# Two transformer layers: rotary attention, gated FFN, capped attention, channel mixing

A Trainium2 kernel in Tile, and a series of changes to it. Each change is traced through the code, then its result is given.

The kernel takes `NB` batches of 512 tokens by 256 features through two layers: rotary attention with a gated feed-forward block, then tanh-capped attention with a token-shifted channel-mixing block. Operands of the projections are split into high and low `F32R` parts, and `mm3` lets TensorE sum three products per block into PSUM banks, which ScalarE and VectorE empty while GpSimd masks, rounds and normalises. Each layer is a set of Python generators that `weave` interleaves step by step, so several batches and head groups are in flight together. Tiles come from tagged pools with a fixed number of slots per tag; the dependencies between accesses to a tile, and the release of its slot after the last access, order the engines. Split weights and the activations in `xmid` reach the second layer through DRAM tiles.

## The inputs

The reference program's inputs, by name, type and shape:

~~~text
L0_attn_x: float32 [8, 512, 256]
L0_attn_Wq: float32 [256, 256]
L0_attn_bq: float32 [256]
L0_attn_Wk: float32 [256, 256]
L0_attn_bk: float32 [256]
L0_attn_Wv: float32 [256, 256]
L0_attn_bv: float32 [256]
L0_attn_Wo: float32 [256, 256]
L0_attn_bo: float32 [256]
L0_ffn_w_gate: int32 [768, 256]
L0_ffn_w_up: int32 [768, 256]
L0_ffn_w_down: int32 [256, 768]
L1_attn_Wq: float32 [1024, 256]
L1_attn_Wk: float32 [1024, 256]
L1_attn_Wv: float32 [1024, 256]
L1_attn_Wo: float32 [256, 1024]
L1_ffn_W_r: float32 [256, 256]
L1_ffn_W_k: float32 [256, 256]
L1_ffn_W_v: float32 [256, 256]
L1_ffn_mu_r: float32 [256]
L1_ffn_mu_k: float32 [256]
~~~

## The kernel

This version passes the check below.

~~~python
from contextlib import ExitStack
import numpy as np
import concourse.bass as bass
import concourse.tile as tile
from concourse import mybir
from concourse.masks import make_identity
from concourse._compat import with_exitstack
F32 = mybir.dt.float32
F32R = mybir.dt.float32r
BF16 = mybir.dt.bfloat16
I32 = mybir.dt.int32
AF = mybir.ActivationFunctionType
ALU = mybir.AluOpType
AX = mybir.AxisListType
PSUM = bass.MemoryType.PSUM
DRAM = bass.MemoryType.DRAM
P = 128
T = 512
D = 256
NT = T // P
EPS = 1e-5
NEG = -1.0e30
CHUNKS = ((0,), (3, 1), (2,))
LB, LS, LV, LA, LP = 2, 3, 3, 4, 5
def weave(*tasks):
    live = [[0, n, i, g] for i, (n, g) in enumerate(tasks)]
    while live:
        live.sort(key=lambda t: (t[0] / t[1], t[2]))
        try:
            next(live[0][3])
            live[0][0] += 1
        except StopIteration:
            live.pop(0)
def pieces(gen, k, total):
    n = -(-total // k)
    def part(last):
        i = 0
        for _ in gen:
            i += 1
            yield
            if i == n and not last:
                return
    return [(n, part(i == k - 1)) for i in range(k)]
def chain(*gens):
    for g in gens:
        yield from g
@with_exitstack
def sandwich(ctx: ExitStack, tc: tile.TileContext, a, out, NB):
    nc = tc.nc
    const = ctx.enter_context(tc.tile_pool(name="const", bufs=1))
    dram = ctx.enter_context(tc.tile_pool(name="dram", bufs=1, space=DRAM))
    def f32(ap):
        return ap.bitcast(F32)
    ident = const.tile([P, P], F32, name="ident")
    make_identity(nc, ident)
    identb = const.tile([P, P], BF16, name="identb")
    nc.vector.tensor_copy(identb, ident)
    maskf = const.tile([P, P], F32, name="maskf")
    nc.gpsimd.memset(maskf, 0.0)
    nc.gpsimd.affine_select(maskf, maskf, pattern=[[-1, P]], compare_op=ALU.is_ge, fill=NEG,
                            base=0, channel_multiplier=1)
    maskb = const.tile([P, P], BF16, name="maskb")
    nc.vector.tensor_copy(maskb, maskf)
    mhalf = const.tile([P, NT], F32, name="mhalf")
    nc.gpsimd.memset(mhalf, -0.5)
    xmid = [dram.tile([T, D], F32, name=f"xmid{b}") for b in range(NB)]
    def rnd(dst, src):
        nc.gpsimd.tensor_scalar(dst, src, 1.0, 0.0, op0=ALU.mult, op1=ALU.add)
    def sub(dst, x, hi):
        nc.vector.tensor_tensor(dst, x, f32(hi), op=ALU.subtract)
    def tok(p):
        return p.rearrange("p (t d) -> p t d", d=D)
    def load_x(wk, src, name, bufs):
        x = wk.tile([P, NT, D], F32, tag="x", name=name, bufs=bufs)
        nc.sync.dma_start(x, src.rearrange("(t p) d -> p t d", p=P))
        return x
    def layernorm(wk, src, dst):
        st = wk.tile([P, NT, 6], F32, tag="lnst", name="lnst", bufs=3)
        mv = wk.tile([P, NT, 2], F32, tag="lnmv", name="lnmv", bufs=3)
        rs = wk.tile([P, NT], F32, tag="lnrs", name="lnrs", bufs=3)
        for t in range(NT):
            nc.vector.bn_stats(st[:, t, :], src[:, t, :])
        for t in range(NT):
            nc.vector.bn_aggr(mv[:, t, :], st[:, t, :])
        nc.gpsimd.tensor_scalar(rs, mv[:, :, 1], EPS, 0.0, op0=ALU.add, op1=ALU.add)
        nc.gpsimd.tensor_tensor(rs, rs, mhalf, op=ALU.pow)
        nm = wk.tile([P, NT], F32, tag="lnnm", name="lnnm", bufs=3)
        nc.vector.scalar_tensor_tensor(nm, mv[:, :, 0], -1.0, rs, op0=ALU.mult, op1=ALU.mult)
        for t in range(NT):
            nc.gpsimd.tensor_scalar(dst[:, t, :], src[:, t, :], rs[:, t:t + 1], nm[:, t:t + 1],
                                    op0=ALU.mult, op1=ALU.add)
    def mm3(out_, terms):
        n = len(terms)
        for i, (s, m) in enumerate(terms):
            nc.tensor.matmul(out_, s, m, start=(i == 0), stop=(i == n - 1))
    def terms_T(W, w, X):
        (Wh, Wl), (Xh, Xl) = W, X
        r = []
        for c in range(Wh.shape[1]):
            r += [(Wh[:, c, w], Xh[:, c, :]), (Wh[:, c, w], Xl[:, c, :]), (Wl[:, c, w], Xh[:, c, :])]
        return r
    def terms_tok(W, w, X, t):
        (Wh, Wl), (Xh, Xl) = W, X
        k = slice(t * P, (t + 1) * P)
        r = []
        for c in range(Wh.shape[1]):
            r += [(Xh[:, c, k], Wh[:, c, w]), (Xh[:, c, k], Wl[:, c, w]), (Xl[:, c, k], Wh[:, c, w])]
        return r
    ALLD = slice(0, D)
    def split_chunk(stage, hi, lo, src, dequant):
        n = hi.shape[-1]
        if dequant is None:
            w = stage.tile([P, 512], F32, tag="wst", name="wst", bufs=2)
            nc.sync.dma_start(w[:, :n], src)
        else:
            wi = stage.tile([P, 512], I32, tag="wsi", name="wsi", bufs=2)
            nc.sync.dma_start(wi[:, :n], src)
            w = stage.tile([P, 512], F32, tag="wst", name="wst", bufs=2)
            nc.gpsimd.tensor_scalar(w[:, :n], wi[:, :n], dequant, 0.0, op0=ALU.mult, op1=ALU.add)
        nc.scalar.activation(hi, w[:, :n], AF.Copy)
        sub(lo, w[:, :n], hi)
    def resident(pool, stage, name, shape, src, dequant=None):
        hi = pool.tile(shape, F32R, name=name + "_h", bufs=1)
        lo = pool.tile(shape, F32R, name=name + "_l", bufs=1)
        for c in range(shape[1]):
            for n0 in range(0, shape[2], 512):
                cols = slice(n0, min(n0 + 512, shape[2]))
                split_chunk(stage, hi[:, c, cols], lo[:, c, cols], src[:, c, cols], dequant)
        return hi, lo
    def causal(pt, kbs):
        g, n = pt.shape[1], len(kbs)
        ap = pt[:, :, 0:n * P].rearrange("p g (k c) -> p g k c", c=P)
        nc.gpsimd.affine_select(ap, ap, pattern=[[0, g], [0, n], [1, P]], compare_op=ALU.is_ge, fill=0.0,
                                base=0, channel_multiplier=-1)
    def make_helpers(wk, ps, nmm):
        def bank(tag, bufs, name):
            return ps.tile([P, 512], F32, tag=tag, name=name, bufs=bufs)
        def mmb(name):
            return bank("mm", nmm, name)
        def transposed(xn):
            for c in range(2):
                pt = mmb("ptr")
                for t in range(NT):
                    nc.tensor.transpose(pt[:, t * P:(t + 1) * P], xn[:, t, c * P:(c + 1) * P], ident)
                yield c, pt
        def split_T(xn, tag):
            h = wk.tile([P, 2, T], F32R, tag=tag + "h", name=tag + "h", bufs=1)
            l = wk.tile([P, 2, T], F32R, tag=tag + "l", name=tag + "l", bufs=1)
            for c, pt in transposed(xn):
                nc.scalar.activation(h[:, c, :], pt, AF.Copy)
                sub(l[:, c, :], pt, h[:, c, :])
            return h, l
        return bank, mmb, transposed, split_T
    pre = {}
    def prepare(stage, name, src, piece):
        C, N = src.shape[1], src.shape[2]
        res = []
        for c0, c1, n0, n1 in piece:
            d = dram.tile([P, 2, c1 - c0, n1 - n0], F32, name=f"{name}_{c0}_{n0}")
            for c in range(c0, c1):
                for m in range(n0, n1, 512):
                    w = min(512, n1 - m)
                    hl = stage.tile([P, 2, 512], F32R, tag="phl", name="phl", bufs=2)
                    split_chunk(stage, hl[:, 0, :w], hl[:, 1, :w], src[:, c, m:m + w], None)
                    nc.sync.dma_start(d[:, :, c - c0, m - n0:m - n0 + w], f32(hl[:, :, :w]))
                    yield
            res.append(d)
        pre[name] = res
    wff = [dram.tile([P, 2, 768], F32, name=f"wff{f}") for f in range(6)]
    def prepare_ffn(stage):
        for k, (n, sc) in enumerate((("wg", 1.0), ("wu", 1.0), ("wd", 0.5))):
            src = a[n]
            for i in range(3):
                wi = stage.tile([P, 512], I32, tag="wsi", name="wsi", bufs=2)
                if k < 2:
                    nc.sync.dma_start(wi.rearrange("p (c n) -> p c n", c=2), src[:, :, 256 * i:256 * i + 256])
                else:
                    nc.sync.dma_start(wi.rearrange("p (c n) -> p c n", c=2), src[:, 2 * i:2 * i + 2, :])
                w = stage.tile([P, 512], F32, tag="wst", name="wst", bufs=2)
                nc.gpsimd.tensor_scalar(w, wi, 1.0 / 127.0, sc, op0=ALU.mult, op1=ALU.mult)
                hl = stage.tile([P, 2, 512], F32R, tag="phl", name="phl", bufs=2)
                nc.scalar.activation(hl[:, 0, :], w, AF.Copy)
                sub(hl[:, 1, :], w, hl[:, 0, :])
                for j in range(2):
                    d = wff[2 * i + j][:, :, 256 * k:256 * k + 256]
                    if k < 2:
                        for c in range(2):
                            nc.sync.dma_start(d[:, :, c * P:c * P + P], f32(hl[:, :, 256 * c + 128 * j:256 * c + 128 * j + 128]))
                    else:
                        nc.sync.dma_start(d, f32(hl[:, :, 256 * j:256 * j + 256]))
                yield
    def prepare_all(stage):
        yield from prepare(stage, "wq1", a["wq1"], [(0, 2, 0, 1024)])
        yield from prepare(stage, "wk1", a["wk1"], [(0, 2, 0, 1024)])
        yield from prepare(stage, "wv1", a["wv1"], [(0, 2, 256 * i, 256 * i + 256) for i in range(4)])
        yield from prepare(stage, "wo1", a["wo1"], [(0, 4, 0, D), (4, 8, 0, D)])
        for n in ("wr", "wkk", "wvv"):
            yield from prepare(stage, n, a[n], [(0, 2, 0, D)])
    with ExitStack() as c1:
        wp = c1.enter_context(tc.tile_pool(name="w0", bufs=1))
        stage = c1.enter_context(tc.tile_pool(name="s0", bufs=2))
        wk = c1.enter_context(tc.tile_pool(name="k0", bufs=2))
        ps = c1.enter_context(tc.tile_pool(name="ps0", bufs=1, space=PSUM))
        bank, mmb, transposed, split_T = make_helpers(wk, ps, 3)
        xs = {}
        xs[0] = load_x(wk, a["x"][0], "x0", 4)
        Wq = resident(wp, stage, "wq0", [P, 2, D], a["wq0"])
        Wk = resident(wp, stage, "wk0", [P, 2, D], a["wk0"])
        bqk = wp.tile([P, 2, 2], F32, name="bqk")
        nc.sync.dma_start(bqk, a["bqk"])
        cos = wp.tile([P, 1, T], F32, name="cos")
        sin = wp.tile([P, 1, T], F32, name="sin")
        nc.sync.dma_start(cos[:, 0, :], a["cos"])
        nc.sync.dma_start(sin[:, 0, :], a["sin"])
        Wv = resident(wp, stage, "wv0", [P, 2, D], a["wv0"])
        def bias_rows(name):
            s = stage.tile([1, D], F32, tag="bst", name="bst", bufs=1)
            nc.sync.dma_start(s, a[name])
            h = stage.tile([1, D], F32R, tag="bsh", name="bsh", bufs=1)
            l = stage.tile([1, D], F32R, tag="bsl", name="bsl", bufs=1)
            nc.vector.tensor_copy(h, s)
            sub(l, s, h)
            r = wp.tile([2, D], F32R, name=name)
            nc.sync.dma_start(f32(r[0:1, :]), f32(h))
            nc.sync.dma_start(f32(r[1:2, :]), f32(l))
            return r
        bv, bo = bias_rows("bv"), bias_rows("bo")
        Wo = resident(wp, stage, "wo0", [P, 2, D], a["wo0"])
        onesf = wk.tile([P, T], F32, tag="yu", name="onesf")[:2, :]
        nc.gpsimd.memset(onesf, 1.0)
        one2 = wp.tile([2, P], F32R, name="one2")
        nc.vector.tensor_copy(one2, onesf[:, :P])
        ST = [wp.tile([P, 4, 2, T], F32R, name=f"st{i}") for i in range(2)]
        for i in range(2):
            for h in range(2):
                for s in range(4):
                    nc.sync.dma_start(f32(ST[i][64 * h + 48:64 * h + 50, s, 1, :]), onesf)
        V0 = [wp.tile([P, NT, 288], F32, name=f"v0_{i}") for i in range(2)]
        for i in range(2):
            nc.gpsimd.memset(V0[i], 1.0)
        zd = [dram.tile([3, P, 2, T], F32, name=f"zd{i}") for i in range(3)]
        X, ytok = {}, {}
        def sP(b):
            if b not in xs:
                xs[b] = load_x(wk, a["x"][b], f"x{b}", 4)
            yield
            xn = wk.tile([P, NT, D], F32, tag="xn", name="xn", bufs=1)
            layernorm(wk, xs[b], xn)
            X[b] = split_T(xn, "xa")
            yield
        def sV(b):
            for g in range(2):
                p = mmb("pv")
                for j in range(2):
                    mm3(p[:, j * D:(j + 1) * D], terms_tok(Wv, ALLD, X[b], 2 * g + j) + [(one2, bv)])
                    yield
                nc.vector.tensor_copy(V0[b % 2][:, 2 * g:2 * g + 2, 0:272].rearrange("p t (h d) -> p t h d", d=17)[:, :, :, 0:16],
                                      p.rearrange("p (t h d) -> p t h d", t=2, d=16))
        def sA(b, u):
            z = wk.tile([P, 2, T], F32, tag="z", name="z", bufs=1)
            for i, W in enumerate((Wq, Wk)):
                p = mmb("pq")
                mm3(p, terms_T(W, slice(u * P, u * P + P), X[b]))
                nc.scalar.activation(z[:, i, :], p, AF.Identity, bias=bqk[:, i, u:u + 1])
                yield
            zr = wk.tile([P, 2, T], F32, tag="zr", name="zr", bufs=1)
            zp = z.rearrange("(i two) q t -> i two q t", two=2)
            zrp = zr.rearrange("(i two) q t -> i two q t", two=2)
            nc.sync.dma_start(zrp[:, 0], zp[:, 1])
            nc.sync.dma_start(zrp[:, 1], zp[:, 0])
            nc.vector.tensor_tensor(z, z, cos.to_broadcast([P, 2, T]), op=ALU.mult)
            nc.gpsimd.tensor_tensor(zr, zr, sin.to_broadcast([P, 2, T]), op=ALU.mult)
            nc.vector.tensor_tensor(z, z, zr, op=ALU.add)
            yield
            Z = wk.tile([P, 4, T], F32R, tag="Z", name="Z", bufs=1)
            rnd(Z[:, 1:3, :], z)
            sub(Z[:, 0:4:3, :], z, Z[:, 1:3, :])
            for c, k in enumerate((slice(1, 3), slice(1, 4, 2), slice(0, 3, 2))):
                nc.sync.dma_start(zd[(2 * b + u) % 3][c], f32(Z[:, k]))
            yield
        def sS(b, u, h):
            S = ST[u]
            src = zd[(2 * b + u) % 3].rearrange("c (s h r) k t -> c h r s (k t)", h=2, r=16)
            for c in range(3):
                d = 64 * h + 16 * c
                nc.sync.dma_start(f32(S[d:d + 16]).rearrange("r s k t -> r s (k t)"), src[c, h])
                yield
        def sB(b, u, h):
            S, r = ST[u], 64 * h
            mx = wk.tile([P, NT, 4], F32, tag="mx", name="mx")
            for qb, g in ((3, 1), (2, 1), (1, 2), (0, 4)):
                n = (qb + 1) * P
                for s0 in range(0, 4, g):
                    p = bank("sc", 3, "psS")
                    for i in range(g):
                        s = s0 + i
                        nc.tensor.matmul(p[:, i * n:(i + 1) * n], S[r:r + 48, s, 0, qb * P:n], S[r:r + 48, s, 1, :n],
                                         start=True, stop=False)
                        nc.tensor.matmul(p[:, i * n + qb * P:(i + 1) * n], identb, maskb, start=False, stop=True)
                    nc.vector.tensor_reduce(mx[:, qb, s0:s0 + g], p[:, :g * n].rearrange("p (g n) -> p g n", n=n),
                                            AX.X, ALU.max)
                    yield
            nm = wk.tile([P, NT, 4, 2], F32R, tag="nm", name="nm")
            nc.vector.tensor_scalar(nm[:, :, :, 0], mx, -1.0, 0.0, op0=ALU.mult, op1=ALU.add)
            nc.vector.scalar_tensor_tensor(nm[:, :, :, 1], mx, -1.0, f32(nm[:, :, :, 0]),
                                           op0=ALU.mult, op1=ALU.subtract)
            pm = mmb("pm")
            for qb in range(NT):
                nc.tensor.transpose(pm[:8, qb * P:(qb + 1) * P], f32(nm[:, qb]).rearrange("p s i -> p (s i)"), ident)
            mr = wk.tile([8, T], F32R, tag="mr", name="mr", bufs=1)
            nc.scalar.activation(mr, pm[:8, :], AF.Copy)
            for s in range(4):
                nc.sync.dma_start(f32(S[r + 48:r + 50, s, 0, :]), f32(mr[2 * s:2 * s + 2, :]))
            yield
        def sC(b, u, h):
            S, r = ST[u], 64 * h
            pav = bank("av", 2, "pav")
            for kbs in CHUNKS:
                W = sum(T - kb * P for kb in kbs)
                pt = wk.tile([P, 4, W], F32, tag="pt", name="pt", bufs=3)
                for s in range(4):
                    p = bank("sc", 3, "psT")
                    o = 0
                    for kb in kbs:
                        n = T - kb * P
                        nc.tensor.matmul(p[:, o:o + n], S[r:r + 50, s, 1, kb * P:(kb + 1) * P],
                                         S[r:r + 50, s, 0, kb * P:], start=True, stop=True)
                        o += n
                    nc.scalar.activation(pt[:, s, :], p[:, :W], AF.Exp, scale=0.25)
                    yield
                causal(pt, kbs)
                o = 0
                for kb in kbs:
                    n = T - kb * P
                    for s in range(4):
                        c = 17 * (8 * u + 2 * s + h)
                        nc.tensor.matmul(pav[32 * s:32 * s + 32, kb * P:], V0[b % 2][:, kb, c:c + 32],
                                         pt[:, s, o:o + n], start=(kb == 0), stop=(kb == 2))
                    o += n
                    yield
            yu = wk.tile([P, T], F32, tag="yu", name="yu")
            nc.scalar.activation(yu, pav, AF.Copy)
            py = mmb("py")
            for t in range(NT):
                nc.tensor.transpose(py[:, t * P:(t + 1) * P], yu[:, t * P:(t + 1) * P], ident)
            pv = py.rearrange("p (t s e) -> p t s e", s=4, e=32)
            rc = wk.tile([P, NT, 4, 1], F32, tag="rc", name="rc", bufs=2)
            nc.vector.reciprocal(rc, pv[:, :, :, 16:17])
            if u == 0 and h == 0:
                ytok[b] = wk.tile([P, NT, D], F32, tag="ytok", name="ytok", bufs=1)
            yv = ytok[b].rearrange("p t (u s h e) -> p t u s h e", u=2, h=2, e=16)[:, :, u, :, h]
            for t in range(NT):
                nc.vector.tensor_tensor(yv[:, t], pv[:, t, :, 0:16], rc[:, t].to_broadcast([P, 4, 16]), op=ALU.mult)
            yield
        def residual(b, y):
            layernorm(wk, y, y)
            nc.vector.tensor_tensor(xs[b], xs[b], y, op=ALU.add)
        def out_tok(y, half, W, Yhl, extra, name):
            for g in range(2):
                p = mmb(name)
                for j in range(2):
                    mm3(p[:, j * D:(j + 1) * D], terms_tok(W, ALLD, Yhl, 2 * g + j) + extra)
                    yield
                yg = y[:, 2 * g:2 * g + 2, :]
                if half == 0:
                    nc.scalar.activation(yg, tok(p), AF.Copy)
                else:
                    nc.vector.tensor_tensor(yg, yg, tok(p), op=ALU.add)
        def sD(b):
            yhl = split_T(ytok.pop(b), "xf")
            yield
            y = wk.tile([P, NT, D], F32, tag="yres", name="yres", bufs=1)
            yield from out_tok(y, 0, Wo, yhl, [(one2, bo)], "po")
            residual(b, y)
            yield
        FX, FH = {}, {}
        def sF0(b):
            xn = wk.tile([P, NT, D], F32, tag="xn", name="xn", bufs=1)
            layernorm(wk, xs[b], xn)
            FX[b] = split_T(xn, "xf")
            yield
        def sF1(b, half):
            hh = wk.tile([P, 3, T], F32R, tag="hh", name="hh", bufs=1)
            hl = wk.tile([P, 3, T], F32R, tag="hl", name="hl", bufs=1)
            if half == 0:
                FH[b] = wk.tile([P, NT, D], F32, tag="yres", name="yres", bufs=1)
            wd = []
            for k in range(3):
                W = wk.tile([P, 2, 512], F32R, tag="wgu", name="wgu", bufs=2)
                nc.sync.dma_start(f32(W), wff[3 * half + k][:, :, 0:512])
                W2 = wk.tile([P, 2, D], F32R, tag="wd", name="wd", bufs=4)
                nc.sync.dma_start(f32(W2), wff[3 * half + k][:, :, 512:768])
                def part(o):
                    return tuple(W[:, i, o:o + 256].rearrange("p (c n) -> p c n", c=2) for i in range(2))
                wd.append(W2)
                g = mmb("pg")
                mm3(g, terms_T(part(0), slice(0, P), FX[b]))
                yield
                up = mmb("pu")
                mm3(up, terms_T(part(256), slice(0, P), FX[b]))
                yield
                th = wk.tile([P, T], F32, tag="th", name="th")
                nc.scalar.activation(th, g, AF.Tanh, scale=0.5)
                nc.vector.scalar_tensor_tensor(th, th, 1.0, g, op0=ALU.add, op1=ALU.mult)
                nc.vector.tensor_tensor(th, th, up, op=ALU.mult)
                rnd(hh[:, k, :], th)
                sub(hl[:, k, :], th, hh[:, k, :])
                yield
            class Pick:
                def __init__(self, i):
                    self.i = i
                    self.shape = (P, 3, D)
                def __getitem__(self, key):
                    return wd[key[1]][:, self.i, :]
            yield from out_tok(FH[b], half, (Pick(0), Pick(1)), (hh, hl), [], "pd")
            if half == 1:
                residual(b, FH.pop(b))
                nc.sync.dma_start(xmid[b].rearrange("(t p) d -> p t d", p=P), xs[b])
                yield
        prep = prepare_all(stage)
        def some(gen, n):
            for _ in range(n):
                if next(gen, "end") == "end":
                    return
                yield
        for _ in prepare_ffn(stage):
            pass
        def ffn(b):
            return pieces(chain(sD(b), sF0(b), sF1(b, 0), sF1(b, 1)), 4, 35)
        todo = {}
        def at(n, k, gen):
            todo.setdefault(n, []).append((k, gen))
        for m in range(4 * NB):
            b, u, h = m // 4, m // 2 % 2, m % 2
            at(m, 20, sC(b, u, h))
            at(m - LB, 13, sB(b, u, h))
            at(m - LS, 3, sS(b, u, h))
            if h == 0:
                at(m - LA, 5, sA(b, u))
            if m % 4 == 0:
                at(m - LP, 2, sP(b))
                at(m - LV, 4, sV(b))
                for i, (k, gen) in enumerate(ffn(b)):
                    at(m + 4 + i, k, gen)
            if m >= 2:
                at(m, 2, some(prep, 2))
        for m in sorted(todo):
            weave(*todo[m])
        for _ in prep:
            pass
    with ExitStack() as c2:
        wp = c2.enter_context(tc.tile_pool(name="w1", bufs=1))
        wk = c2.enter_context(tc.tile_pool(name="k1", bufs=2))
        ps = c2.enter_context(tc.tile_pool(name="ps1", bufs=1, space=PSUM))
        bank, mmb, transposed, split_T = make_helpers(wk, ps, 2)
        def fetch(pool, src, tag=None, name=None, bufs=1):
            t = pool.tile(list(src.shape), F32R, tag=tag or name, name=name, bufs=bufs)
            nc.sync.dma_start(f32(t), src)
            return t[:, 0], t[:, 1]
        Wq = fetch(wp, pre["wq1"][0], name="wq1")
        Wk = fetch(wp, pre["wk1"][0], name="wk1")
        mu = wp.tile([P, 2, 2], F32, name="mu")
        nc.sync.dma_start(mu, a["mu"])
        sf = wk.tile([P, T], F32, tag="yn", name="self")
        nc.sync.dma_start(sf[:8, :2 * P], a["sel1"].rearrange("k w m -> k (w m)"))
        sel1 = wp.tile([8, 2, P], F32R, name="sel1")
        nc.vector.tensor_copy(sel1.rearrange("k w m -> k (w m)"), sf[:8, :2 * P])
        V1 = [wp.tile([P, NT, D], F32, name=f"v1_{i}") for i in range(2)]
        ones32 = wp.tile([P, 32], F32, name="ones32")
        nc.gpsimd.memset(ones32, 1.0)
        xs, X, QK, dens, yus, ys, Y = {}, {}, {}, {}, {}, {}, {}
        def sP(b):
            xs[b] = load_x(wk, xmid[b], f"x{b}", 3)
            yield
            xn = wk.tile([P, NT, D], F32, tag="xf", name="xn", bufs=1)
            layernorm(wk, xs[b], xn)
            X[b] = split_T(xn, "xa")
            yield
        def sV(b, q):
            W = fetch(wk, pre["wv1"][q], tag="wvs", name="wvs", bufs=1)
            for g in range(2):
                p = mmb("pv")
                for j in range(2):
                    mm3(p[:, j * D:(j + 1) * D], terms_tok(W, ALLD, X[b], 2 * g + j))
                    yield
                nc.scalar.activation(V1[q % 2][:, 2 * g:2 * g + 2, :], tok(p), AF.Copy)
        def sA(b, pr):
            w = slice(pr * P, pr * P + P)
            HL = wk.tile([P, 3, T], F32R, tag="HL", name="HL", bufs=1)
            Q = wk.tile([P, 5, T], F32R, tag="QK", name="QK", bufs=4)
            p = mmb("pq")
            mm3(p, terms_T(Wq, w, X[b]))
            yield
            nc.scalar.activation(HL[:, 1, :], p, AF.Copy)
            sub(HL[:, 0, :], p, HL[:, 1, :])
            p = mmb("pk")
            mm3(p, terms_T(Wk, w, X[b]))
            yield
            nc.scalar.activation(HL[:, 2, :], p, AF.Copy)
            sub(Q[:, 4, :], p, HL[:, 2, :])
            lo, hi = slice(0, 64), slice(64, 128)
            nc.sync.dma_start(f32(Q[lo, 0:2, :]), f32(HL[lo, 1:3, :]))
            nc.sync.dma_start(f32(Q[hi, 0:2, :]), f32(HL[lo, 0:3:2, :]))
            nc.sync.dma_start(f32(Q[hi, 2:4, :]), f32(HL[hi, 1:3, :]))
            nc.sync.dma_start(f32(Q[lo, 2:4, :]), f32(HL[hi, 0:3:2, :]))
            QK[b, pr] = Q
            yield
        def sC(b, q):
            Qs = [QK.pop((b, 2 * q + i)) for i in range(2)]
            v = V1[q % 2]
            py = [bank("av", 3, "pav") for _ in range(2)]
            pd = bank("av", 3, "pdn")
            pts = []
            for kbs in CHUNKS:
                W = sum(T - kb * P for kb in kbs)
                pt = wk.tile([P, 4, W], F32, tag="pt", name="pt", bufs=3)
                pts.append(pt)
                for hd in range(4):
                    Q, i = Qs[hd // 2], hd % 2
                    r = slice(64 * i, 64 * i + 64)
                    p = bank("sc", 3, "psT")
                    o = 0
                    for kb in kbs:
                        n = T - kb * P
                        kk = slice(kb * P, (kb + 1) * P)
                        nc.tensor.matmul(p[:, o:o + n], Q[:, 2 * i + 1, kk], Q[:, 2 * i, kb * P:],
                                         start=True, stop=False)
                        nc.tensor.matmul(p[:, o:o + n], Q[r, 4, kk], Q[r, 2 * i, kb * P:], start=False, stop=True)
                        o += n
                    nc.scalar.activation(pt[:, hd, :], p[:, :W], AF.Tanh, scale=0.125 / 50.0)
                    yield
                    if i == 1:
                        nc.scalar.activation(pt[:, hd - 1:hd + 1, :], pt[:, hd - 1:hd + 1, :], AF.Exp, scale=50.0)
                causal(pt, kbs)
                o = 0
                for kb in kbs:
                    n = T - kb * P
                    for hd in range(4):
                        i = hd % 2
                        nc.tensor.matmul(py[hd // 2][64 * i:64 * i + 64, kb * P:], v[:, kb, 64 * hd:64 * hd + 64],
                                         pt[:, hd, o:o + n], start=(kb == 0), stop=(kb == 2))
                    yield
                    if kb > 0:
                        acc = pts[0][:, :, kb * P:]
                        nc.gpsimd.tensor_tensor(acc, acc, pt[:, :, o:o + n], op=ALU.add)
                    o += n
            for hd in range(4):
                nc.tensor.matmul(pd[32 * hd:32 * hd + 32, :], ones32, pts[0][:, hd, :], start=True, stop=True)
            yu = []
            for i in range(2):
                y = wk.tile([P, T], F32, tag="yu", name="yu", bufs=2)
                nc.scalar.activation(y, py[i], AF.Copy)
                yu.append(y)
            dn = wk.tile([P, T], F32, tag="dn", name="dn", bufs=2)
            nc.scalar.activation(dn, pd, AF.Copy)
            yus[b, q] = (yu, dn)
            yield
        def sN(b, q):
            if q % 2 == 0:
                Y[b, q // 2] = tuple(wk.tile([P, 4, T], F32R, tag=n, name=n, bufs=1) for n in ("yh", "yl"))
            yh, yl = Y[b, q // 2]
            yu, dn = yus.pop((b, q))
            pd = mmb("pden")
            for t in range(NT):
                nc.tensor.transpose(pd[:, t * P:(t + 1) * P], dn[:, t * P:(t + 1) * P], ident)
            rc = wk.tile([P, NT, 4], F32, tag="rc", name="rc", bufs=2)
            nc.vector.reciprocal(rc, pd.rearrange("p (t h e) -> p t h e", h=4, e=32)[:, :, :, 0])
            rhl = wk.tile([P, NT, 2, 4], F32R, tag="rhl", name="rhl", bufs=2)
            nc.vector.tensor_copy(rhl[:, :, 0, :], rc)
            sub(rhl[:, :, 1, :], rc, rhl[:, :, 0, :])
            pr = mmb("prec")
            for t in range(NT):
                nc.tensor.transpose(pr[:8, t * P:(t + 1) * P], f32(rhl[:, t]).rearrange("p i h -> p (i h)"), ident)
            R = wk.tile([8, T], F32R, tag="R", name="R", bufs=1)
            nc.scalar.activation(R, pr[:8, :], AF.Copy)
            yield
            for i in range(2):
                w = 2 * (q % 2) + i
                pb = mmb("pb")
                nc.tensor.matmul(pb, sel1[:, i, :], R, start=True, stop=True)
                nc.vector.tensor_tensor(yu[i], yu[i], pb, op=ALU.mult)
                rnd(yh[:, w, :], yu[i])
                sub(yl[:, w, :], yu[i], yh[:, w, :])
                yield
        def sO(b, half):
            W = fetch(wk, pre["wo1"][half], tag="wos", name="wos", bufs=1)
            yh, yl = Y.pop((b, half))
            if half == 0:
                ys[b] = wk.tile([P, NT, D], F32, tag="yres", name="yres", bufs=1)
            for g in range(2):
                p = mmb("po")
                for j in range(2):
                    mm3(p[:, j * D:(j + 1) * D], terms_tok(W, ALLD, (yh, yl), 2 * g + j))
                    yield
                yg = ys[b][:, 2 * g:2 * g + 2, :]
                if half == 0:
                    nc.scalar.activation(yg, tok(p), AF.Copy)
                else:
                    nc.vector.tensor_tensor(yg, yg, tok(p), op=ALU.add)
            if half == 1:
                residual(b, ys[b])
                yield
        def residual(b, y):
            layernorm(wk, y, y)
            nc.vector.tensor_tensor(xs[b], xs[b], y, op=ALU.add)
        def sR(b):
            xn = wk.tile([P, NT, D], F32, tag="t4", name="xn", bufs=3)
            layernorm(wk, xs[b], xn)
            yield
            xf = wk.tile([P, 2, T + 1], F32, tag="xf", name="xf", bufs=1)
            nc.gpsimd.memset(xf[:, :, 0:1], 0.0)
            for c, pt in transposed(xn):
                nc.scalar.activation(xf[:, c, 1:], pt, AF.Copy)
            dx = wk.tile([P, 2, T], F32, tag="t4", name="dx", bufs=3)
            nc.gpsimd.tensor_tensor(dx, xf[:, :, 1:], xf[:, :, :T], op=ALU.subtract)
            yield
            def mixed(i):
                h = wk.tile([P, 2, T], F32R, tag="mh", name="mh", bufs=1)
                l = wk.tile([P, 2, T], F32R, tag="ml", name="ml", bufs=1)
                for c in range(2):
                    z = wk.tile([P, T], F32, tag="yn", name="xz")
                    nc.vector.scalar_tensor_tensor(z, dx[:, c, :], mu[:, i, c:c + 1], xf[:, c, :T],
                                                   op0=ALU.mult, op1=ALU.add)
                    rnd(h[:, c, :], z)
                    sub(l[:, c, :], z, h[:, c, :])
                return h, l
            W = fetch(wk, pre["wr"][0], tag="wrs", name="wrs", bufs=1)
            m = mixed(0)
            yield
            r = wk.tile([P, NT, D], F32, tag="t4", name="rr", bufs=3)
            for g in range(2):
                p = mmb("pr")
                for j in range(2):
                    mm3(p[:, j * D:(j + 1) * D], terms_tok(W, ALLD, m, 2 * g + j))
                    yield
                nc.scalar.activation(r[:, 2 * g:2 * g + 2, :], tok(p), AF.Tanh, scale=0.5)
            nc.gpsimd.tensor_scalar(r, r, 0.5, 0.5, op0=ALU.mult, op1=ALU.add)
            W = fetch(wk, pre["wkk"][0], tag="wrs", name="wrs", bufs=1)
            m = mixed(1)
            yield
            kh = wk.tile([P, 2, T], F32R, tag="t4", name="kkh", bufs=3)
            kl = wk.tile([P, 2, T], F32R, tag="t4", name="kkl", bufs=3)
            for c in range(2):
                p = mmb("pkk")
                mm3(p, terms_T(W, slice(c * P, c * P + P), m))
                k = wk.tile([P, T], F32, tag="yn", name="kr")
                nc.scalar.activation(k, p, AF.Relu)
                nc.gpsimd.tensor_tensor(k, k, k, op=ALU.mult)
                rnd(kh[:, c, :], k)
                sub(kl[:, c, :], k, kh[:, c, :])
                yield
            W = fetch(wk, pre["wvv"][0], tag="wrs", name="wrs", bufs=1)
            for g in range(2):
                p = mmb("pvv")
                for j in range(2):
                    mm3(p[:, j * D:(j + 1) * D], terms_tok(W, ALLD, (kh, kl), 2 * g + j))
                    yield
                rg = r[:, 2 * g:2 * g + 2, :]
                nc.vector.tensor_tensor(rg, rg, tok(p), op=ALU.mult)
            residual(b, r)
            nc.sync.dma_start(out[b].rearrange("(t p) d -> p t d", p=P), xs[b])
            yield
        todo = {}
        def at(n, *tasks):
            for i, t in enumerate(tasks):
                todo.setdefault(n + i, []).append(t)
        for b in range(NB):
            n = 4 * b
            nxt = [sP(b + 1)] if b + 1 < NB else []
            if b == 0:
                at(-2, (2, sP(0)))
            for q in range(4):
                at(n + q, (22, sC(b, q)))
                at(n + q - 1, (6 + 2 * (q == 3), chain(sA(b, 2 * q), sA(b, 2 * q + 1), *(nxt if q == 3 else []))))
                at(n + q - 1, (4, sV(b, q)))
            at(n + 1, (3, chain(*([sO(b - 1, 1)] if b else []), sN(b, 0))))
            at(n + 2, (3, sN(b, 1)))
            at(n + 3, (7, chain(sO(b, 0), sN(b, 2))))
            at(n + 4, (3, sN(b, 3)))
            if b == NB - 1:
                at(n + 5, (5, sO(b, 1)))
            at(n + 6, *pieces(sR(b), 2, 16))
        for n in sorted(todo):
            weave(*todo[n])
def layout(inp):
    f = np.float32
    def kt(w):
        o, i = w.shape
        return np.ascontiguousarray(w.T.reshape(i // P, P, o).transpose(1, 0, 2))
    perm = np.array([16 * h + 8 * half + d for h in range(16) for d in range(8) for half in range(2)])
    r = {"x": inp["L0_attn_x"]}
    r["wq0"] = kt(inp["L0_attn_Wq"][perm])
    r["wk0"] = kt(inp["L0_attn_Wk"][perm])
    r["wv0"] = kt(inp["L0_attn_Wv"])
    r["wo0"] = kt(inp["L0_attn_Wo"])
    r["bqk"] = np.ascontiguousarray(
        np.stack([inp["L0_attn_bq"][perm], inp["L0_attn_bk"][perm]]).reshape(2, 2, P).transpose(2, 0, 1))
    r["bv"] = inp["L0_attn_bv"].reshape(1, D)
    r["bo"] = inp["L0_attn_bo"].reshape(1, D)
    r["wg"] = kt(inp["L0_ffn_w_gate"])
    r["wu"] = kt(inp["L0_ffn_w_up"])
    r["wd"] = kt(inp["L0_ffn_w_down"])
    r["wq1"] = kt(inp["L1_attn_Wq"])
    r["wk1"] = kt(inp["L1_attn_Wk"])
    r["wv1"] = kt(inp["L1_attn_Wv"])
    r["wo1"] = kt(inp["L1_attn_Wo"])
    r["wr"] = kt(inp["L1_ffn_W_r"])
    r["wkk"] = kt(inp["L1_ffn_W_k"])
    r["wvv"] = kt(inp["L1_ffn_W_v"])
    r["mu"] = np.ascontiguousarray(
        np.stack([inp["L1_ffn_mu_r"], inp["L1_ffn_mu_k"]]).reshape(2, 2, P).transpose(2, 0, 1))
    theta = (f(1.0) / np.power(f(10000.0), np.arange(0, 16, 2, dtype=f) / f(16))).astype(f)
    ang = (np.arange(1, T + 1, dtype=f)[:, None] * theta[None, :]).astype(f).astype(np.float64)
    c, s = np.cos(ang).astype(f), np.sin(ang).astype(f)
    r["cos"] = np.ascontiguousarray(np.stack([c, c], -1).reshape(T, 16).T[None].repeat(8, 0).reshape(P, T))
    r["sin"] = np.ascontiguousarray(np.stack([-s, s], -1).reshape(T, 16).T[None].repeat(8, 0).reshape(P, T))
    sel1 = np.zeros((8, 2, P), f)
    for m in range(P):
        for w in range(2):
            sel1[2 * w + m // 64, w, m] = sel1[4 + 2 * w + m // 64, w, m] = 1.0
    r["sel1"] = sel1
    return r
def kernel(**inputs):
    import concourse.bacc as bacc
    from concourse.bass_utils import run_bass_kernel_spmd
    inp = {k: np.asarray(v) for k, v in inputs.items()}
    NB = inp["L0_attn_x"].shape[0]
    nc = bacc.Bacc("TRN2", target_bir_lowering=False, num_devices=1)
    arrays, aps = {}, {}
    for n, v in layout(inp).items():
        v = np.ascontiguousarray(v)
        arrays[f"in_{n}"] = v
        aps[n] = nc.dram_tensor(f"in_{n}", v.shape, mybir.dt.from_np(v.dtype), kind="ExternalInput").ap()
    out = nc.dram_tensor("out_0_dram", (NB, T, D), F32, kind="ExternalOutput").ap()
    with tile.TileContext(nc, schedule_with_timeline_sim=True) as tc:
        sandwich(tc, aps, out, NB)
    r = run_bass_kernel_spmd(nc, [arrays], core_ids=[0])
    return r.results[0]["out_0_dram"]
~~~

## The check

Each version is built for the chip and then run in the instruction-level simulator with its race detector on. The run must end, and the outputs must be finite and agree with the reference within bounds. A version can fail by a data race (a PSUM bank conflict among them), a semaphore race, a deadlock, NaN or inf, wrong values, a read of memory that it has not written, or a refusal by the build. The simulator fills memory that was never written with NaN and refuses most reads of bytes that still belong to an earlier tile. Tile gives a tile its slot at its first write; tiles of one tag take their slots in the order in which the code first writes them, while other ready work may be reordered; a deadlock over slots is found when the kernel is built.

## Change 1, to the kernel above

~~~diff
--- before.py
+++ after.py
@@ -193,7 +193,7 @@
         yield from prepare(stage, "wq1", a["wq1"], [(0, 2, 0, 1024)])
         yield from prepare(stage, "wk1", a["wk1"], [(0, 2, 0, 1024)])
         yield from prepare(stage, "wv1", a["wv1"], [(0, 2, 256 * i, 256 * i + 256) for i in range(4)])
-        yield from prepare(stage, "wo1", a["wo1"], [(0, 4, 0, D), (4, 8, 0, D)])
+        yield from prepare(stage, "wo1", a["wo1"], [(2 * i, 2 * i + 2, 0, D) for i in range(4)])
         for n in ("wr", "wkk", "wvv"):
             yield from prepare(stage, n, a[n], [(0, 2, 0, D)])
     with ExitStack() as c1:
@@ -452,7 +452,7 @@
         wp = c2.enter_context(tc.tile_pool(name="w1", bufs=1))
         wk = c2.enter_context(tc.tile_pool(name="k1", bufs=2))
         ps = c2.enter_context(tc.tile_pool(name="ps1", bufs=1, space=PSUM))
-        bank, mmb, transposed, split_T = make_helpers(wk, ps, 2)
+        bank, mmb, transposed, split_T = make_helpers(wk, ps, 3)
         def fetch(pool, src, tag=None, name=None, bufs=1):
             t = pool.tile(list(src.shape), F32R, tag=tag or name, name=name, bufs=bufs)
             nc.sync.dma_start(f32(t), src)
@@ -508,12 +508,11 @@
         def sC(b, q):
             Qs = [QK.pop((b, 2 * q + i)) for i in range(2)]
             v = V1[q % 2]
-            py = [bank("av", 3, "pav") for _ in range(2)]
-            pd = bank("av", 3, "pdn")
+            py = [bank("av", 2, "pav") for _ in range(2)]
             pts = []
             for kbs in CHUNKS:
                 W = sum(T - kb * P for kb in kbs)
-                pt = wk.tile([P, 4, W], F32, tag="pt", name="pt", bufs=3)
+                pt = wk.tile([P, 4, W], F32, tag="pt", name="pt", bufs=4)
                 pts.append(pt)
                 for hd in range(4):
                     Q, i = Qs[hd // 2], hd % 2
@@ -542,8 +541,9 @@
                     yield
                     if kb > 0:
                         acc = pts[0][:, :, kb * P:]
-                        nc.gpsimd.tensor_tensor(acc, acc, pt[:, :, o:o + n], op=ALU.add)
+                        nc.vector.tensor_tensor(acc, acc, pt[:, :, o:o + n], op=ALU.add)
                     o += n
+            pd = bank("sc", 3, "pdn")
             for hd in range(4):
                 nc.tensor.matmul(pd[32 * hd:32 * hd + 32, :], ones32, pts[0][:, hd, :], start=True, stop=True)
             yu = []
@@ -556,9 +556,7 @@
             yus[b, q] = (yu, dn)
             yield
         def sN(b, q):
-            if q % 2 == 0:
-                Y[b, q // 2] = tuple(wk.tile([P, 4, T], F32R, tag=n, name=n, bufs=1) for n in ("yh", "yl"))
-            yh, yl = Y[b, q // 2]
+            yh, yl = Y[b, q] = tuple(wk.tile([P, 2, T], F32R, tag=n, name=n, bufs=1) for n in ("yh", "yl"))
             yu, dn = yus.pop((b, q))
             pd = mmb("pden")
             for t in range(NT):
@@ -579,13 +577,13 @@
                 pb = mmb("pb")
                 nc.tensor.matmul(pb, sel1[:, i, :], R, start=True, stop=True)
                 nc.vector.tensor_tensor(yu[i], yu[i], pb, op=ALU.mult)
-                rnd(yh[:, w, :], yu[i])
-                sub(yl[:, w, :], yu[i], yh[:, w, :])
-                yield
-        def sO(b, half):
-            W = fetch(wk, pre["wo1"][half], tag="wos", name="wos", bufs=1)
-            yh, yl = Y.pop((b, half))
-            if half == 0:
+                rnd(yh[:, i, :], yu[i])
+                sub(yl[:, i, :], yu[i], yh[:, i, :])
+                yield
+        def sO(b, q):
+            W = fetch(wk, pre["wo1"][q], tag="wos", name="wos", bufs=1)
+            yh, yl = Y.pop((b, q))
+            if q == 0:
                 ys[b] = wk.tile([P, NT, D], F32, tag="yres", name="yres", bufs=1)
             for g in range(2):
                 p = mmb("po")
@@ -593,11 +591,11 @@
                     mm3(p[:, j * D:(j + 1) * D], terms_tok(W, ALLD, (yh, yl), 2 * g + j))
                     yield
                 yg = ys[b][:, 2 * g:2 * g + 2, :]
-                if half == 0:
+                if q == 0:
                     nc.scalar.activation(yg, tok(p), AF.Copy)
                 else:
                     nc.vector.tensor_tensor(yg, yg, tok(p), op=ALU.add)
-            if half == 1:
+            if q == 3:
                 residual(b, ys[b])
                 yield
         def residual(b, y):
@@ -673,12 +671,9 @@
                 at(n + q, (22, sC(b, q)))
                 at(n + q - 1, (6 + 2 * (q == 3), chain(sA(b, 2 * q), sA(b, 2 * q + 1), *(nxt if q == 3 else []))))
                 at(n + q - 1, (4, sV(b, q)))
-            at(n + 1, (3, chain(*([sO(b - 1, 1)] if b else []), sN(b, 0))))
-            at(n + 2, (3, sN(b, 1)))
-            at(n + 3, (7, chain(sO(b, 0), sN(b, 2))))
-            at(n + 4, (3, sN(b, 3)))
-            if b == NB - 1:
-                at(n + 5, (5, sO(b, 1)))
+            for q in range(4):
+                at(n + q + 1, (7 if q else 3, chain(*([sO(b, q - 1)] if q else []), sN(b, q))))
+            at(n + 5, (5, sO(b, 3)))
             at(n + 6, *pieces(sR(b), 2, 16))
         for n in sorted(todo):
             weave(*todo[n])
~~~

The change splits `wo1` into four pieces, runs `sO` once per `q` with two-wide `yh` and `yl`, gives `mm` three banks, takes `pd` from `sc`, and adds into `acc` on VectorE. Two things are to be checked: whether `sO(b, 3)` reads its one-slot `yh` and `yl` before `sN(b + 1, 0)` reuses them, and whether `pd` obtains an `sc` bank without a circular wait.

Step `n + 5` of batch b is step `n + 1` of the next, so `weave` interleaves `sO(b, 3)`, weight 5, with `sN(b + 1, 0)`, weight 3. `sN` first writes `yh`, in `rnd(yh[:, i, :], yu[i])`, on its second resumption, at 1/3. `sO` has then been resumed at 0 and 1/5; its `g = 1` matmuls, at 2/5 and 3/5, stand later and still read the old pair. The new tile takes the one slot at its first write, which waits for all accesses to the old tile. Those matmuls need only the old pair, `W` and an `mm` bank, and `pb` frees its bank at the multiply into `yu[i]`, ahead of `rnd`. The reads come first without a circle. For other `q`, `chain` runs `sO(b, q - 1)` ahead of `sN(b, q)`.

Each `sC` writes 12 `psT` tiles in `sc`, then `pd`. The `pd` matmuls read `pts[0]` after the three adds, whose operands come from Tanh over all 12. Those banks are therefore read out, and the next `sC` writes its `psT` after `pd`. The tags take 3 + 2 + 3 = 8 banks.

Verdict: it passes the check.

Result: the version passed the check.

## Change 2, on top of change 1

~~~diff
--- before.py
+++ after.py
@@ -508,11 +508,12 @@
         def sC(b, q):
             Qs = [QK.pop((b, 2 * q + i)) for i in range(2)]
             v = V1[q % 2]
-            py = [bank("av", 2, "pav") for _ in range(2)]
+            py = [bank("av", 3, "pav") for _ in range(2)]
+            pd = bank("av", 3, "pdn")
             pts = []
             for kbs in CHUNKS:
                 W = sum(T - kb * P for kb in kbs)
-                pt = wk.tile([P, 4, W], F32, tag="pt", name="pt", bufs=4)
+                pt = wk.tile([P, 4, W], F32, tag="pt", name="pt", bufs=3)
                 pts.append(pt)
                 for hd in range(4):
                     Q, i = Qs[hd // 2], hd % 2
~~~

The change gives tag `av` three buffers, adds a `pd` from it at the top of `sC` ahead of the later `pd` from `sc`, and gives `pt` three buffers. Two things are to be checked: whether the `mm`, `av` and `sc` tags together fit in the eight PSUM banks, and whether three `pt` slots suffice while `pts[0]` is held until the `pd` matmuls.

`bank` asks for `[P, 512]` in F32, which is 512 × 4 = 2048 bytes per partition. In pool `ps1`, tag `mm` has 3 buffers from `make_helpers(wk, ps, 3)`, tag `sc` has 3, shared by `psT` and the later `pd`, and tag `av` now has 3. That makes 9 × 2048 = 18432 bytes per partition. The Trainium skill's page "PSUM — Partial Sum Buffer" gives eight banks of 2 KiB, or 16384 bytes.

The first layer's pool `ps0` is closed with `c1`, so `ps1` has all of PSUM to itself and is still one bank too large. The first `pd` is never written, because `pd = bank("sc", 3, "pdn")` rebinds the name before the matmuls. That saves nothing: a tag reserves the buffers it declares, and `bank("av", 3, "pav")` alone declares three.

As to `pt`, one `sC` writes three tiles into three slots. `pts[0]` goes back after the `pd` matmuls, which need nothing from the next `sC`, so three slots suffice. The PSUM pool cannot be placed, and the build ends there.

Verdict: the build refuses it.

Result: the version was refused by the build.

~~~text
ValueError: Not enough space for pool "ps1" with 18 kb per partition, max_allocated=0 in MemoryType.PSUM. There was 8 banks left
  Pool allocated at kernel.py:454
  line 732, in kernel: sandwich(tc, aps, out, NB)
~~~

## Change 3, on top of change 1

~~~diff
--- before.py
+++ after.py
@@ -452,7 +452,7 @@
         wp = c2.enter_context(tc.tile_pool(name="w1", bufs=1))
         wk = c2.enter_context(tc.tile_pool(name="k1", bufs=2))
         ps = c2.enter_context(tc.tile_pool(name="ps1", bufs=1, space=PSUM))
-        bank, mmb, transposed, split_T = make_helpers(wk, ps, 3)
+        bank, mmb, transposed, split_T = make_helpers(wk, ps, 2)
         def fetch(pool, src, tag=None, name=None, bufs=1):
             t = pool.tile(list(src.shape), F32R, tag=tag or name, name=name, bufs=bufs)
             nc.sync.dma_start(f32(t), src)
@@ -573,7 +573,6 @@
             nc.scalar.activation(R, pr[:8, :], AF.Copy)
             yield
             for i in range(2):
-                w = 2 * (q % 2) + i
                 pb = mmb("pb")
                 nc.tensor.matmul(pb, sel1[:, i, :], R, start=True, stop=True)
                 nc.vector.tensor_tensor(yu[i], yu[i], pb, op=ALU.mult)
~~~

The change returns the second layer's `mm` tag from three PSUM banks to two and deletes the assignment to `w` in `sN`. Two things are to be checked: whether the woven `sA`, `sV`, `sO`, `sN` and `sR` can always obtain an `mm` bank without a circular wait, and whether `sO(b, 3)` can finish reading `yh` and `yl` before `sN(b + 1, 0)` needs their slots.

`sO`, `sV` and `sR` yield between the two halves of a `p`, and `sA` yields before its copy, so the code can have more than two `mm` tiles open. A third then waits at its first write. The remaining matmuls and the copy of an open `p` need no further `mm` bank and may be scheduled ahead of that write. The copies go to `HL`, `QK`, `V1`, `ys[b]`, the split tiles of `sP` and the tiles of `sR`, which wait only for accesses standing earlier in the code. In `sN`, `pd` ends in `rc`, `pr` in `R` and each `pb` in `yu[i]`, one after another. Two banks keep turning over.

In step `n + 5`, `sN(b + 1, 0)` first writes `yh` at 1/3, while the `g = 1` matmuls of `sO(b, 3)` come at 2/5 and 3/5. The write waits for them in the single slot. They need one bank; `pd`, `pr` and the first `pb` precede them in the tag, and none of their readers touches `yh` or `yl`. The bank comes free, the old pair is read, and the slots pass on. Nothing reads `w`.

Verdict: it passes the check.

Result: the version passed the check.
